# A change to a kernel

A Trainium2 kernel in Tile for eight cores. Each change is traced through the code before it is run; then its result is given, and at the end why.

## The inputs

From the reference program:

~~~python
kernel_name = 'mk_seq_postln_d1_jaxref_r8_69b791'
~~~

The reference program's inputs, by name, type and shape, before any split over the cores:

~~~text
L0_attn_x: bfloat16 [1, 1024, 256]
L0_attn_wq: bfloat16 [256, 256]
L0_attn_wk: bfloat16 [256, 64]
L0_attn_wv: bfloat16 [256, 64]
L0_attn_wo: bfloat16 [256, 256]
L0_ffn_router_weight: bfloat16 [16, 256]
L0_ffn_router_bias: bfloat16 [16]
L0_ffn_gate_up_proj: bfloat16 [16, 256, 512]
L0_ffn_gate_up_proj_bias: bfloat16 [16, 512]
L0_ffn_down_proj: bfloat16 [16, 256, 256]
L0_ffn_down_proj_bias: bfloat16 [16, 256]
~~~

## The kernel

This version passes the check below.

~~~python
import numpy as np
import ml_dtypes
from concourse import bass, mybir
from concourse.libnrt import PhysicalAddress, get_dma_mask_from_physical, logical_to_physical_core_id
F32 = mybir.dt.float32
BF16 = mybir.dt.bfloat16
ALU = mybir.AluOpType
ACTF = mybir.ActivationFunctionType
AX = mybir.AxisListType
ENG = mybir.EngineType
NEG = -30000.0
EPS = 1e-5
def input_shard_spec():
    return {}
def _tables():
    bf = ml_dtypes.bfloat16
    inv = 1.0 / 10000.0 ** (np.arange(0, 8, 2) / 8.0)
    pos = np.arange(192)[None, :] * inv[np.arange(8) % 4][:, None]
    cos, sin = np.cos(pos), np.sin(pos)
    ssin = sin.copy()
    ssin[:4] *= -1.0
    s = 1.0 / np.sqrt(8.0)
    tq = np.concatenate([cos, sin, cos, -ssin], 0)[:, 64:] * s
    tk = np.concatenate([cos, sin, ssin, cos], 0)
    tab = np.tile(np.concatenate([tq, tk], 1), (4, 1)).astype(np.float32)
    ident = np.eye(128).astype(bf)
    m = np.arange(32)
    band = lambda q, k: np.where((k >= q) & (k <= q + 64), 0.0, NEG)
    kk = np.concatenate([np.arange(32), np.arange(64, 96)])
    parts = np.zeros((8, 32, 640))
    parts[:, :, 0:128] = np.tile(np.eye(32), (1, 4))
    parts[:, :, 128:192] = band(m[:, None], kk[None, :])
    for hf in range(2):
        parts[:, :, 192 + 128 * hf : 320 + 128 * hf] = band(m[:, None] + 32 * hf, np.arange(128)[None, :])
    parts[0, 0, 448:480] = NEG
    parts[0, 1, 480:512] = NEG
    parts[:, 0, 576:640] = 1.0
    parts[:, 1, 576:608] = 1.0
    masks = np.tile(parts, (1, 4, 1)).reshape(8 * 128, 640)
    sel = np.zeros((8, 32, 4, 128))
    for r in range(4):
        sel[:, r, r] = 1.0
    sel[0, 4, :, 0:64] = NEG
    sel = np.tile(sel.reshape(8, 32, 512), (1, 4, 1)).reshape(8 * 128, 512)
    dcol = np.zeros((32, 16))
    dcol[0:16] = np.eye(16)
    dcol[16] = 1.0
    dcol = np.tile(dcol, (4, 1))
    return tab, np.concatenate([ident, dcol], 1).astype(bf), masks.astype(bf), sel.astype(bf)
def kernel(tc, ins, outs):
    nc = tc.nc
    x, wq, wk, wv, wo = (ins["L0_attn_" + n] for n in ("x", "wq", "wk", "wv", "wo"))
    rw, rb, gup, gub, dnp, dnb = (
        ins["L0_ffn_" + n]
        for n in ("router_weight", "router_bias", "gate_up_proj", "gate_up_proj_bias", "down_proj", "down_proj_bias")
    )
    out = outs[0]
    tab_d, ident_d, masks_d, sel_d = (
        nc.inline_tensor(a, name=n) for a, n in zip(_tables(), ("ropetab", "identtab", "masktab", "seltab"))
    )
    xf = x[0]
    pid_sp = nc.sync.partition_id()
    with (
        tc.sbuf_pool(name="one", bufs=1) as one,
        tc.sbuf_pool(name="rot", bufs=3) as rot,
        tc.psum_pool(name="ps", bufs=1) as ps,
    ):
        def bank(tag, shape, dtype, name):
            return ps.tile(shape, dtype, name=name, tag=tag)
        recv = one.tile([128, 8, 256], BF16, name="recv")
        mine = one.tile([128, 256], BF16, name="mine")
        cc_cm = tc.collective(replica_groups=[list(range(8))], shared_outs=[recv[:]], sems=1)
        cc = cc_cm.__enter__()
        ms = tc.manual_schedule(engines={ENG.PE, ENG.Activation, ENG.DVE, ENG.SP, ENG.Pool})
        ms.__enter__()
        def T(shape, dtype, name):
            return one.tile(shape, dtype, name=name)
        x_own = T([128, 256], BF16, "x_own")
        x_halo = T([64, 256], BF16, "x_halo")
        wq_s = T([128, 2, 256], BF16, "wq_s")
        wk_s = T([128, 2, 64], BF16, "wk_s")
        wv_s = T([128, 2, 64], BF16, "wv_s")
        idn = T([128, 144], BF16, "idn")
        ident, dcol = idn[:, 0:128], idn[:, 128:144]
        tabq = T([128, 128], F32, "tabq")
        tabk = T([128, 192], F32, "tabk")
        msk = T([128, 640], BF16, "msk")
        sel = T([128, 4, 128], BF16, "sel")
        wo_s = T([128, 2, 256], BF16, "wo_s")
        rw_s = T([16, 256], BF16, "rw_s")
        gub_s = T([128, 512], BF16, "gub_s")
        dnb_s = T([16, 256], BF16, "dnb_s")
        rb_s = T([1, 16], BF16, "rb_s")
        nc.scalar.dma_start(out=wq_s[:], in_=wq.rearrange("(k p) n -> p k n", p=128))
        nc.scalar.dma_start(out=idn[:], in_=ident_d[:, :])
        nc.scalar.dma_start(out=wk_s[:], in_=wk.rearrange("(k p) n -> p k n", p=128))
        nc.scalar.preload_act_table_set("natural_log_exp_and_others")
        nc.sync.dma_start(out=x_own[:], in_=xf[bass.ds(pid_sp * 128, 128), :])
        nc.sync.dma_start(out=x_halo[:], in_=xf[bass.ds((pid_sp * 128 + 960) % 1024, 64), :])
        nc.gpsimd.dma_start(out=tabq[:], in_=tab_d[:, 0:128])
        nc.gpsimd.dma_start(out=tabk[:], in_=tab_d[:, 128:320])
        nc.gpsimd.dma_start(out=wv_s[:], in_=wv.rearrange("(k p) n -> p k n", p=128))
        nc.sync.dma_start(out=msk[:], in_=masks_d[bass.ds(pid_sp * 128, 128), :])
        nc.sync.dma_start(out=sel[:], in_=sel_d[bass.ds(pid_sp * 128, 128), :].rearrange("p (r k) -> p r k", r=4))
        nc.gpsimd.dma_start(out=wo_s[:], in_=wo.rearrange("(k p) n -> p k n", p=128))
        nc.gpsimd.dma_start(out=rw_s[:], in_=rw[:, :])
        nc.gpsimd.dma_start(out=dnb_s[:], in_=dnb[:, :])
        nc.gpsimd.dma_start(out=rb_s[:], in_=rb[:].unsqueeze(0))
        scr = T([128, 512], BF16, "scr")
        nc.vector.memset(scr[:], 0.0)
        GRP = {(i, j): (i, 0, 4) for i in range(2) for j in range(4)}
        NM = {g: T([128, g[2] - g[1], 32], BF16, "NM%d%d" % g[:2]) for g in sorted(set(GRP.values()))}
        for t in NM.values():
            nc.vector.memset(t[:], 0.0)
            nc.vector.memset(t[0:64, :, 4:5], 1.0)
        eps_t = T([128, 1], F32, "eps_t")
        nc.vector.memset(eps_t[:], EPS)
        one_r = T([1, 128], BF16, "one_r")
        nc.vector.memset(one_r[:], 1.0)
        nc.vector.memset(gub_s[:], 0.0)
        nc.vector.memset(gub_s[:].rearrange("p (n two) -> p n two", two=2)[:, :, 1:2], 1.0)
        Va = T([128, 2, 8, 32], BF16, "Va")
        nc.gpsimd.memset(Va[:], 1.0)
        gu_t, dn_t = [], []
        for e in range(0, 16, 2):
            g = T([128, 2, 2, 512], BF16, f"gu{e}")
            d = T([128, 2, 2, 256], BF16, f"dn{e}")
            gu_t.append(g)
            dn_t.append(d)
            nc.sync.dma_start(out=g[:], in_=gup[e : e + 2].rearrange("e (p k) n -> p e k n", p=128))
            if e == 2:
                for b in range(4):
                    nc.sync.dma_start(out=gub_s[32 * b : 32 * b + 16, :], in_=gub[:, :])
            if e < 14:
                nc.sync.dma_start(out=d[:], in_=dnp[e : e + 2].rearrange("e (c p) n -> p e c n", p=128))
        def warm(dst, n, start=True):
            for _ in range(n):
                nc.tensor.matmul(
                    dst, scr[:, 0:128], scr[:, 0 : dst.shape[-1]], start=start, stop=True, skip_group_check=True
                )
        wm = bank("H", [128, 512], F32, "wm")
        warm(wm[:], 6)
        Wq4 = T([128, 2, 2, 4, 4, 4, 8], BF16, "Wq4")
        wq_v = wq_s[:].rearrange("p k (i j r d) -> p (k i) r j d", i=2, j=4, d=8)
        Wq4v = Wq4[:].rearrange("p k i r j s d -> p (k i) r j s d")
        Wk4 = T([128, 2, 8, 4, 8], BF16, "Wk4")
        wk_v = wk_s[:].rearrange("p k (g d) -> p (k g) d", d=8)
        Wk4v = Wk4[:].rearrange("p k g s d -> p (k g) s d")
        for s in range(4):
            nc.vector.tensor_copy(Wq4v[:, :, :, :, s, :], wq_v)
        nc.vector.tensor_copy(Wk4v[:, :, 0:2, :], wk_v.unsqueeze(2).to_broadcast([128, 16, 2, 8]))
        nc.vector.tensor_copy(Wk4v[:, :, 2:4, 0:4], wk_v[:, :, 4:8].unsqueeze(2).to_broadcast([128, 16, 2, 4]))
        nc.vector.tensor_copy(Wk4v[:, :, 2:4, 4:8], wk_v[:, :, 0:4].unsqueeze(2).to_broadcast([128, 16, 2, 4]))
        xo_p = bank("G", [128, 2, 128], BF16, "xo_p")
        for kc in range(2):
            nc.tensor.transpose(xo_p[:, kc, :], x_own[:, kc * 128 : kc * 128 + 128], ident)
        xT = T([128, 2, 192], BF16, "xT")
        xTo = T([128, 2, 128], BF16, "xTo")
        xTh = T([128, 2, 64], BF16, "xTh")
        nc.vector.tensor_copy(xTo[:], xo_p[:])
        nc.scalar.copy(xT[:, :, 64:192], xTo[:])
        xh_p = bank("F", [128, 2, 64], BF16, "xh_p")
        for kc in range(2):
            nc.tensor.transpose(xh_p[:, kc, :], x_halo[:, kc * 128 : kc * 128 + 128], ident[0:64, 0:64])
        nc.vector.tensor_copy(xTh[:], xh_p[:])
        nc.scalar.copy(xT[:, :, 0:64], xTh[:])
        identT, mq, hk = msk[:, 0:128], msk[:, 128:192], msk[:, 576:640]
        mt = msk[:, 192:448].rearrange("p (h k) -> p h k", h=2)
        hq = msk[:, 448:576]
        pj = [slice(32 * j, 32 * j + 32) for j in range(4)]
        sq, sqt, st = {}, {}, {}
        def sq_masks(i, js, tags):
            for j, tg in zip(js, tags):
                sqt[i, j] = bank(tg, [128, 512], F32, "sq")
                sq[i, j] = sqt[i, j][:, 0:384].rearrange("p (r k) -> p r k", r=4)
            for j in js:
                nc.tensor.matmul(
                    sq[i, j].rearrange("p r (t k) -> p r t k", k=32)[:, :, 0::2, :], identT[pj[j], :],
                    mq[pj[j], :].rearrange("p (t k) -> p t k", t=2).unsqueeze(1).to_broadcast([32, 4, 2, 32]),
                    start=True, stop=False, skip_group_check=True,
                )
            for j in js:
                p2 = slice(32 * j, 32 * j + 2)
                nc.tensor.matmul(
                    sq[i, j][:, :, 0:64], hq[p2, :], hk[p2, :].unsqueeze(1).to_broadcast([2, 4, 64]),
                    start=False, stop=False, skip_group_check=True,
                )
        def sq_scores(i, js):
            for r in range(4):
                for j in js:
                    for b in range(4):
                        nc.tensor.matmul(
                            sq[i, j][32 * b : 32 * b + 32, r, :], Qs[i][pj[j], r, 32 * b : 32 * b + 32],
                            Ks[i][pj[j], 32 * b : 32 * b + 96],
                            start=False, stop=(r == 3), skip_group_check=True, tile_position=(32 * j, 32 * b),
                        )
        def reduce(i, j):
            nc.vector.tensor_reduce(
                out=NM[GRP[i, j]][:, j - GRP[i, j][1], 0:4], in_=sq[i, j], axis=AX.X, op=ALU.max, negate=True
            )
        def st_masks(i, js, tags):
            for j, tg in zip(js, tags):
                st[i, j] = bank(tg, [128, 2, 4, 64], F32, "st")
            for hf in range(2):
                for j in js:
                    nc.tensor.matmul(
                        st[i, j][:].rearrange("p b r q -> p (b r) q")[:, :, 32 * hf : 32 * hf + 32], mt[pj[j], hf, :],
                        identT[pj[j], 0:32].unsqueeze(1).to_broadcast([32, 8, 32]),
                        start=(hf == 0), stop=False, skip_group_check=True,
                    )
        def st_scores(i, js):
            for b in range(2):
                for j in js:
                    nc.tensor.matmul(
                        st[i, j][:, b], Ks[i][pj[j], 64 * b : 64 * b + 128], Qs[i][pj[j], :, 64 * b : 64 * b + 64],
                        start=False, stop=False, skip_group_check=True,
                    )
        def st_shift(i, js):
            for r in range(4):
                for j in js:
                    nc.tensor.matmul(
                        st[i, j][:, :, r, :], sel[pj[j - GRP[i, j][1]], r, :],
                        NTs[GRP[i, j]][pj[j - GRP[i, j][1]], :].rearrange("p (b q) -> p b q", b=2),
                        start=False, stop=(r == 3), skip_group_check=True,
                    )
        def exp(i, j):
            Ps[i, j] = T([128, 2, 4, 64], BF16, f"Ps{i}{j}")
            nc.scalar.activation(Ps[i, j][:], st[i, j][:], ACTF.Exp)
        def av(i, j):
            for r in range(4):
                for b in range(2):
                    nc.tensor.matmul(
                        o_p[i][64 * b : 64 * b + 64, 4 * j + r, :], Ps[i, j][:, b, r, :],
                        Va[:, b, 4 * i + j, :], start=True, stop=True, skip_group_check=True,
                    )
        Ps, o_p, NTs = {}, {}, {}
        Ks = [T([128, 192], BF16, f"Ks{i}") for i in range(2)]
        Qs = [T([128, 4, 128], BF16, f"Qs{i}") for i in range(2)]
        def proj_k(i, dst):
            for kc in range(2):
                w = Wk4[:, kc, 4 * i : 4 * i + 4].rearrange("p g s d -> p (g s d)")
                for c0, c1, t in ((0, 64, xTh), (64, 192, xTo)):
                    nc.tensor.matmul(
                        dst[:, c0:c1], w, t[:, kc, :], start=(kc == 0 and c0 == 0), stop=(kc == 1),
                        skip_group_check=True,
                    )
        def proj_q(i, rs, dst):
            for n, r in enumerate(rs):
                for kc in range(2):
                    w = Wq4[:, kc, i, r].rearrange("p j s d -> p (j s d)")
                    nc.tensor.matmul(
                        dst[:, n, :], w, xTo[:, kc, :], start=(kc == 0), stop=(kc == 1), skip_group_check=True
                    )
        def tq(n):
            return tabq[:].unsqueeze(1).to_broadcast([128, n, 128])
        q0a = bank("E", [128, 2, 128], F32, "q0a")
        q0b = bank("G", [128, 2, 128], F32, "q0b")
        k0 = bank("F", [128, 192], F32, "k0")
        proj_q(0, (0, 1), q0a)
        proj_k(0, k0[:])
        proj_q(0, (2, 3), q0b)
        nc.vector.tensor_tensor(out=Qs[0][:, 0:2], in0=q0a[:], in1=tq(2), op=ALU.mult)
        nc.vector.tensor_tensor(out=Ks[0][:], in0=k0[:], in1=tabk[:], op=ALU.mult)
        nc.vector.tensor_tensor(out=Qs[0][:, 2:4], in0=q0b[:], in1=tq(2), op=ALU.mult)
        sq_masks(0, [0, 1, 2, 3], "ABCD")
        q1 = bank("E", [128, 4, 128], F32, "q1")
        proj_q(1, range(4), q1)
        nc.vector.tensor_tensor(out=Qs[1][:], in0=q1[:], in1=tq(4), op=ALU.mult)
        sq_scores(0, [0, 1, 2, 3])
        kv = bank("H", [128, 320], F32, "kv")
        proj_k(1, kv[:, 0:192])
        for b in range(2):
            for kc in range(2):
                nc.tensor.matmul(
                    kv[:, 192 + 64 * b : 256 + 64 * b], xT[:, kc, 64 * b : 64 * b + 128], wv_s[:, kc, :],
                    start=(kc == 0), stop=(kc == 1), skip_group_check=True,
                )
        def shift_t(g, tag):
            n = 32 * (g[2] - g[1])
            nt = bank(tag, [n, 128], BF16, "nt")
            nc.tensor.transpose(nt[:], NM[g][:].rearrange("p j c -> p (j c)"), ident)
            NTs[g] = T([n, 128], BF16, "NTs%d%d" % g[:2])
            return lambda: nc.vector.tensor_copy(NTs[g][:], nt[:])
        def sq_warm(i, j, n):
            warm(sqt[i, j][:, 384:512], n, False)
        nc.scalar.copy(Va[:, :, :, 0:8], kv[:, 192:320].rearrange("p (b g d) -> p b g d", b=2, d=8))
        reduce(0, 0)
        nc.vector.tensor_tensor(out=Ks[1][:], in0=kv[:, 0:192], in1=tabk[:], op=ALU.mult)
        reduce(0, 1)
        reduce(0, 2)
        reduce(0, 3)
        wm1 = bank("E", [128, 512], F32, "wm1")
        warm(wm1[:], 4)
        sq_masks(1, [0, 1, 2, 3], "EFGH")
        sq_scores(1, [0, 1, 2, 3])
        st_masks(0, [0, 1, 2], "ABC")
        st_scores(0, [0, 1, 2])
        nt_copy = shift_t((0, 0, 4), "D")
        reduce(1, 0)
        nt_copy()
        sq_warm(1, 3, 4)
        st_shift(0, [0, 1, 2])
        reduce(1, 1)
        reduce(1, 2)
        reduce(1, 3)
        st_masks(0, [3], "D")
        st_scores(0, [3])
        st_shift(0, [3])
        for j in range(4):
            exp(0, j)
        st_masks(1, [0, 1, 2], "EFG")
        nt_copy = shift_t((1, 0, 4), "A")
        nt_copy()
        st_scores(1, [0, 1, 2])
        st_masks(1, [3], "H")
        st_scores(1, [3])
        st_shift(1, [0, 1, 2, 3])
        o_p[0] = bank("B", [128, 16, 32], F32, "o0")
        for j in range(4):
            av(0, j)
        for j in range(4):
            exp(1, j)
        at_t = bank("D", [128, 512], F32, "at_p")
        at_p = at_t[:, 0:256]
        nc.tensor.matmul(at_p, ident, x_own[:], start=True, stop=False, skip_group_check=True)
        o_p[1] = bank("A", [128, 16, 32], F32, "o1")
        def at_warm(n):
            warm(at_t[:, 256:512], n, False)
        OT = [T([128, 128], BF16, f"OT{i}") for i in range(2)]
        def norm(i):
            rden = rot.tile([128, 16], F32, name="rden")
            nc.vector.reciprocal(rden[:], o_p[i][:, :, 8])
            On = T([128, 16, 8], BF16, f"On{i}")
            nc.vector.tensor_tensor(
                out=On[:], in0=o_p[i][:, :, 0:8], in1=rden[:].unsqueeze(2).to_broadcast([128, 16, 8]), op=ALU.mult
            )
            return On
        def proj_t(i, On, tag):
            ot_p = bank(tag, [128, 128], BF16, "ot_p")
            nc.tensor.transpose(ot_p[:], On[:].rearrange("p h d -> p (h d)"), ident)
            nc.vector.tensor_copy(OT[i][:], ot_p[:])
        def proj_o(i):
            nc.tensor.matmul(at_p, OT[i][:], wo_s[:, i, :], start=False, stop=(i == 1), skip_group_check=True)
        at_warm(1)
        On0 = norm(0)
        av(1, 0)
        av(1, 1)
        rwT = T([128, 2, 16], BF16, "rwT")
        rwv = rw_s[:].rearrange("e (p k) -> e k p", k=2)
        rwt_p = bank("C", [128, 2, 16], BF16, "rwt_p")
        for kc in range(2):
            nc.tensor.transpose(rwt_p[:, kc, :], rwv[:, kc], ident[0:16, 0:16])
        proj_t(0, On0, "E")
        av(1, 2)
        at_warm(1)
        av(1, 3)
        nc.scalar.copy(rwT[:], rwt_p[:])
        proj_o(0)
        at_warm(4)
        On1 = norm(1)
        proj_t(1, On1, "F")
        at_warm(2)
        proj_o(1)
        G, SETS, PE_BIAS = {}, ("EF", "GH", "AB"), (0, 1)
        gubv = gub_s[:].rearrange("p (c n two) -> p two c n", c=2, two=2)
        def gu_banks(p):
            G[p] = [bank(t, [128, 2, 2, 128], F32, f"gu_p{p}") for t in SETS[p % 3]]
        def bias():
            for p in PE_BIAS:
                gu_banks(p)
            for c in range(2):
                for p in PE_BIAS:
                    for k in range(2):
                        row = slice(64 * p + 32 * k, 64 * p + 32 * k + 17)
                        nc.tensor.matmul(
                            G[p][k][:, c], gubv[row, k, c],
                            dcol[row, 2 * p : 2 * p + 2].unsqueeze(2).to_broadcast([17, 2, 128]),
                            start=(c == 0), stop=False, skip_group_check=True,
                        )
        def gu_half(p, ty, logits=False):
            gw = gu_t[p][:].rearrange("p e k (c n two) -> p e k two c n", c=2, two=2)
            for ee in range(2):
                for kc in range(2):
                    if logits and ee == 0:
                        nc.tensor.matmul(lg, x2T[kc], rwT[:, kc, :], start=False, stop=(kc == 1), skip_group_check=True)
                    for c in range(2):
                        nc.tensor.matmul(
                            G[p][ty][:, c, ee], gw[:, ee, kc, ty, c], x2T[kc],
                            start=(p not in PE_BIAS and ee == 0 and kc == 0 and c == 0),
                            stop=(c == 1 and kc == 1), skip_group_check=True,
                        )
        def gate_up(p, logits=False):
            if p not in PE_BIAS:
                gu_banks(p)
            gu_half(p, 1, logits)
            gu_half(p, 0)
        def layernorm(dst, src):
            st6 = rot.tile([128, 6], F32, name="st6")
            nc.vector.bn_stats(st6[:], src)
            mv = rot.tile([128, 2], F32, name="mv")
            nc.vector.bn_aggr(mv[:], st6[:])
            rstd = rot.tile([128, 1], F32, name="rstd")
            nc.scalar.activation(rstd[:], mv[:, 1:2], ACTF.Ln, bias=eps_t[:])
            nc.scalar.activation(rstd[:], rstd[:], ACTF.Exp, scale=-0.5)
            cen = rot.tile([128, 256], F32, name="cen")
            nc.vector.tensor_scalar(out=cen[:], in0=src, scalar1=mv[:, 0:1], scalar2=None, op0=ALU.subtract)
            nc.vector.tensor_scalar(out=dst, in0=cen[:], scalar1=rstd[:], scalar2=None, op0=ALU.mult)
        x2 = T([128, 256], BF16, "x2")
        x2v = x2[:].rearrange("t (p k) -> t k p", k=2)
        bias()
        wm2 = bank("B", [128, 512], F32, "wm2")
        warm(wm2[:], 5)
        layernorm(x2[:], at_p)
        nc.scalar.preload_act_table_set("silu_and_others")
        lg_t = bank("C", [128, 80], F32, "lg")
        lg, gb_p = lg_t[:, 0:16], lg_t[:, 16:80].rearrange("p (a c e) -> p a c e", a=2, c=2)
        nc.tensor.matmul(lg, one_r[:], rb_s[:], start=True, stop=False, skip_group_check=True)
        for ty in range(2):
            for c in range(2):
                nc.tensor.matmul(
                    gb_p[:, ty, c], gubv[0:16, ty, c], ident[0:16, 0:16], start=False, stop=True, skip_group_check=True
                )
        x2T = []
        for kc in range(2):
            x2t_p = bank("AB"[kc], [128, 128], BF16, "x2t_p")
            nc.tensor.transpose(x2t_p[:], x2v[:, kc], ident)
            t = T([128, 128], BF16, f"x2T{kc}")
            nc.vector.tensor_copy(t[:], x2t_p[:])
            x2T.append(t[:])
        y_t = bank("D", [128, 512], F32, "y_p")
        y_p, sct_p = y_t[:, 0:256], y_t[0:16, 256:384]
        nc.tensor.matmul(y_p, ident, x2[:], start=True, stop=False, skip_group_check=True)
        gate_up(0, logits=True)
        gbT = T([128, 2, 16], F32, "gbT")
        ubT = T([128, 2, 16], F32, "ubT")
        nc.scalar.activation(gbT[:], gb_p[:, 0], ACTF.Copy, scale=1.702)
        nc.scalar.activation(ubT[:], gb_p[:, 1], ACTF.Copy, bias=1.0)
        gate_up(1)
        SILU_MAX = 1.702 * 7.0 / (1.0 + np.exp(-1.702 * 7.0))
        gs, uu, gc, uc, us, aa = {}, {}, {}, {}, {}, {}
        ACT_UP = {4: (1,), 5: (1,), 7: (0, 1)}
        def rt(name):
            return rot.tile([128, 2, 256], BF16, name=name)
        def psum_of(p, ty):
            return G[p][ty][:].rearrange("p c e t -> p c (e t)")
        def act_biased(p, ty, dst, cs):
            for ee in range(2):
                for c in cs:
                    e = 2 * p + ee
                    nc.scalar.activation(
                        dst[:, c, 128 * ee : 128 * ee + 128], G[p][ty][:, c, ee], ACTF.Identity if ty else ACTF.Silu,
                        bias=(ubT if ty else gbT)[:, c, e : e + 1], scale=1.0 if ty else 1.702,
                    )
        def act_u(p):
            uu[p] = rt("uu")
            if p in PE_BIAS:
                nc.scalar.copy(uu[p][:], psum_of(p, 1))
            else:
                act_biased(p, 1, uu[p], ACT_UP.get(p, ()))
        def act_g(p):
            gs[p] = rt("gs")
            if p in PE_BIAS:
                nc.scalar.activation(gs[p][:], psum_of(p, 0), ACTF.Silu, scale=1.702)
            else:
                act_biased(p, 0, gs[p], (0, 1))
        def dve_u(p):
            c0, c1 = 0, 2 - len(ACT_UP.get(p, ()))
            if c1:
                nc.vector.tensor_tensor(
                    out=uu[p][:, c0:c1].rearrange("p c (e t) -> p c e t", e=2), in0=G[p][1][:, c0:c1],
                    in1=ubT[:, c0:c1, 2 * p : 2 * p + 2].unsqueeze(3).to_broadcast([128, c1, 2, 128]), op=ALU.add,
                )
        def clip_u(p):
            uc[p] = rt("uc")
            nc.vector.tensor_scalar(out=uc[p][:], in0=uu[p][:], scalar1=-6.0, scalar2=8.0, op0=ALU.max, op1=ALU.min)
        def clip_g(p, t=slice(0, 256)):
            if t.start == 0:
                gc[p] = rt("gc")
            nc.vector.tensor_scalar(
                out=gc[p][:, :, t], in0=gs[p][:, :, t], scalar1=SILU_MAX, scalar2=1.0 / 1.702, op0=ALU.min, op1=ALU.mult
            )
        def score(p, eng):
            t, o = ((sB[0], 0), (sB[1], 0), (sB[2], 0), (sB[2], 2))[p] if p < 4 else (sBd, 2 * p - 8)
            us[p] = rt("us")
            eng.tensor_tensor(
                out=us[p][:], in0=uc[p][:],
                in1=t[:, o : o + 2, :].rearrange("p e t -> p (e t)").unsqueeze(1).to_broadcast([128, 2, 256]),
                op=ALU.mult,
            )
        def prod(p, t=slice(0, 256)):
            if t.start == 0:
                aa[p] = T([128, 2, 256], BF16, f"aa{p}")
            nc.vector.tensor_tensor(out=aa[p][:, :, t], in0=gc[p][:, :, t], in1=us[p][:, :, t], op=ALU.mult)
        def down(p):
            for ee in range(2):
                for c in range(2):
                    nc.tensor.matmul(
                        y_p, aa[p][:, c, 128 * ee : 128 * ee + 128], dn_t[p][:, ee, c, :], start=False,
                        stop=(p == 7 and ee == 1 and c == 1), skip_group_check=True,
                    )
        lgs = T([128, 16], F32, "lgs")
        nc.vector.tensor_copy(lgs[:], lg)
        top = T([128, 8], F32, "top")
        nc.vector.max(top[:], lgs[:])
        htop = T([128, 1], F32, "htop")
        nc.vector.tensor_scalar(out=htop[:], in0=top[:, 0:1], scalar1=-0.5, scalar2=None, op0=ALU.mult)
        th = T([128, 16], F32, "th")
        act_u(0)
        nc.scalar.activation(th[:], lgs[:], ACTF.Tanh, bias=htop[:], scale=0.5)
        keep = T([128, 16], F32, "keep")
        nc.vector.tensor_scalar(out=keep[:], in0=lgs[:], scalar1=top[:, 3:4], scalar2=None, op0=ALU.is_ge)
        den = T([128, 16], F32, "den")
        nc.vector.tensor_scalar(out=den[:], in0=th[:], scalar1=-1.0, scalar2=1.0, op0=ALU.mult, op1=ALU.add)
        num = T([128, 16], F32, "num")
        nc.vector.scalar_tensor_tensor(
            out=num[:], in0=th[:], scalar=1.0, in1=keep[:], op0=ALU.add, op1=ALU.mult
        )
        nc.vector.reciprocal(den[:], den[:])
        exm = T([128, 16], F32, "exm")
        ssum = T([128, 1], F32, "ssum")
        nc.vector.scalar_tensor_tensor(
            out=exm[:], in0=num[:], scalar=1.0, in1=den[:], op0=ALU.mult, op1=ALU.mult, accum_out=ssum[:]
        )
        nc.vector.reciprocal(ssum[:], ssum[:])
        sc = T([128, 16], BF16, "sc")
        nc.vector.tensor_scalar(out=sc[:], in0=exm[:], scalar1=ssum[:], scalar2=None, op0=ALU.mult)
        sB = [T([128, n, 128], BF16, f"sB{k}") for k, n in enumerate((2, 2, 4))]
        sBd = T([128, 8, 128], BF16, "sBd")
        sc_d = nc.dram_tensor("sc_d", [8, 128], BF16)
        def score_mm(dst, e0, n, start):
            for e in range(n):
                nc.tensor.matmul(
                    dst[:, 128 * e : 128 * e + 128], sc[:, e0 + e : e0 + e + 1].to_broadcast([128, 128]), ident,
                    start=start, stop=True, skip_group_check=True,
                )
        def score_cp(k, src):
            nc.scalar.copy(sB[k][:].rearrange("p e t -> p (e t)"), src)
        act_g(0)
        act_u(1)
        act_g(1)
        gu_banks(2)
        gu_half(2, 1)
        sb1 = bank("C", [128, 512], F32, "sb1")
        sct_p = sb1[0:16, 256:384]
        nc.tensor.matmul(sct_p, sc[:], ident, start=True, stop=True, skip_group_check=True)
        score_mm(sb1, 2, 2, True)
        sb0 = y_t[:, 256:512]
        score_mm(sb0, 0, 2, False)
        scT = T([16, 128], BF16, "scT")
        nc.scalar.copy(scT[:], sct_p)
        nc.sync.dma_start(out=sc_d[:, :], in_=scT[8:16, :])
        nc.sync.dma_start(out=dn_t[7][:], in_=dnp[14:16].rearrange("e (c p) n -> p e c n", p=128))
        nc.sync.dma_start(out=sBd[:], in_=sc_d[:, :].unsqueeze(0).to_broadcast([128, 8, 128]))
        score_cp(0, sb0)
        score_cp(1, sb1[:, 0:256])
        clip_u(0)
        clip_g(0)
        clip_u(1)
        clip_g(1)
        gu_half(2, 0)
        score(1, nc.gpsimd)
        act_u(2)
        dve_u(2)
        gu_banks(3)
        gu_half(3, 1)
        sb2 = bank("C", [128, 512], F32, "sb2")
        score_mm(sb2, 4, 4, True)
        act_g(2)
        score_cp(2, sb2[:])
        gu_half(3, 0)
        score(0, nc.vector)
        prod(0)
        clip_u(2)
        score(2, nc.gpsimd)
        prod(1)
        clip_g(2)
        act_g(3)
        act_u(3)
        down(0)
        dve_u(3)
        clip_u(3)
        score(3, nc.gpsimd)
        clip_g(3)
        prod(2)
        gate_up(4)
        act_u(4)
        act_g(4)
        down(1)
        for p in (4, 5, 6):
            dve_u(p)
            clip_u(p)
            score(p, nc.gpsimd)
            prod(p - 1)
            gate_up(p + 1)
            act_u(p + 1)
            clip_g(p)
            act_g(p + 1)
        clip_u(7)
        score(7, nc.vector)
        prod(6)
        halves = (slice(0, 128), slice(128, 256))
        for t in halves:
            clip_g(7, t)
        for t in halves:
            prod(7, t)
        nc.tensor.matmul(y_p, scT[:], dnb_s[:], start=False, stop=False, skip_group_check=True)
        for p in range(2, 8):
            down(p)
        nc.scalar.preload_act_table_set("natural_log_exp_and_others")
        layernorm(mine[:], y_p)
        nc.scalar.dma_start(out=out[0, 0:128, :], in_=mine[:])
        ms.__exit__(None, None, None)
        for arm in tc.SwitchCoreId([ENG.Pool, ENG.SP]):
            rank = arm.logical % 8
            if rank == 0:
                cc.wait_entry_barrier(synchronizes=[recv[:]])
                n = 0
                for r in range(1, 8):
                    src = logical_to_physical_core_id(arm.logical + r, arm.node_id_4)
                    n += bin(get_dma_mask_from_physical(src, int(arm) % 128)).count("1")
                cc.wait_inc(cc.sems[0], n, acquire=[recv[:]])
                nc.sync.dma_start(
                    out=out[0, 128:1024, :].rearrange("(r p) n -> p r n", p=128), in_=recv[:, 1:8, :]
                )
            else:
                dst = logical_to_physical_core_id(arm.logical - rank, arm.node_id_4)
                pa = PhysicalAddress.from_phys(dst, node_id=arm.node_id_4)
                cc.remote_dma(
                    recv[:, rank, :], mine[:], remote_sem=cc.sems[0], pid=pa.pnc, routing_id=pa.rid,
                    dma_engine_mask=get_dma_mask_from_physical(int(arm) % 128, dst),
                )
        cc_cm.__exit__(None, None, None)
~~~

## The check

Each version is built for the chip and then run in the instruction-level simulator with its race detector on. The run must end, and the outputs must be finite and agree with the reference within bounds. A version can fail by a data race, a semaphore race, a deadlock, NaN or inf, wrong values, a read of memory that it has not written, or a refusal by the build. The simulator fills memory that was never written with NaN and refuses most reads of bytes that still belong to an earlier tile. Tile gives a tile its slot at its first write; tiles of one tag take their slots in the order in which the code first writes them, while other ready work may be reordered; a deadlock over slots is found when the kernel is built.

## Change 1, to the kernel above

~~~diff
--- before.py
+++ after.py
@@ -108,7 +108,7 @@
         nc.gpsimd.dma_start(out=rb_s[:], in_=rb[:].unsqueeze(0))
         scr = T([128, 512], BF16, "scr")
         nc.vector.memset(scr[:], 0.0)
-        GRP = {(i, j): (i, 0, 4) for i in range(2) for j in range(4)}
+        GRP = {(i, j): (i, j & 2, (j & 2) + 2) for i in range(2) for j in range(4)}
         NM = {g: T([128, g[2] - g[1], 32], BF16, "NM%d%d" % g[:2]) for g in sorted(set(GRP.values()))}
         for t in NM.values():
             nc.vector.memset(t[:], 0.0)
@@ -127,7 +127,8 @@
             d = T([128, 2, 2, 256], BF16, f"dn{e}")
             gu_t.append(g)
             dn_t.append(d)
-            nc.sync.dma_start(out=g[:], in_=gup[e : e + 2].rearrange("e (p k) n -> p e k n", p=128))
+            if e < 14:
+                nc.sync.dma_start(out=g[:], in_=gup[e : e + 2].rearrange("e (p k) n -> p e k n", p=128))
             if e == 2:
                 for b in range(4):
                     nc.sync.dma_start(out=gub_s[32 * b : 32 * b + 16, :], in_=gub[:, :])
@@ -263,67 +264,85 @@
         nc.vector.tensor_tensor(out=Ks[0][:], in0=k0[:], in1=tabk[:], op=ALU.mult)
         nc.vector.tensor_tensor(out=Qs[0][:, 2:4], in0=q0b[:], in1=tq(2), op=ALU.mult)
         sq_masks(0, [0, 1, 2, 3], "ABCD")
-        q1 = bank("E", [128, 4, 128], F32, "q1")
-        proj_q(1, range(4), q1)
-        nc.vector.tensor_tensor(out=Qs[1][:], in0=q1[:], in1=tq(4), op=ALU.mult)
-        sq_scores(0, [0, 1, 2, 3])
+        q1a = bank("E", [128, 2, 128], F32, "q1a")
+        proj_q(1, (0, 1), q1a)
         kv = bank("H", [128, 320], F32, "kv")
         proj_k(1, kv[:, 0:192])
+        nc.vector.tensor_tensor(out=Qs[1][:, 0:2], in0=q1a[:], in1=tq(2), op=ALU.mult)
+        nc.vector.tensor_tensor(out=Ks[1][:], in0=kv[:, 0:192], in1=tabk[:], op=ALU.mult)
+        sq_scores(0, [0, 1, 2, 3])
+        q1b = bank("G", [128, 2, 128], F32, "q1b")
+        proj_q(1, (2, 3), q1b)
+        q1s = T([128, 2, 128], F32, "q1s")
+        nc.scalar.copy(q1s[:], q1b[:])
+        nc.gpsimd.tensor_tensor(out=Qs[1][:, 2:4], in0=q1s[:], in1=tq(2), op=ALU.mult)
+        va_p = bank("F", [128, 2, 64], F32, "va_p")
         for b in range(2):
             for kc in range(2):
                 nc.tensor.matmul(
-                    kv[:, 192 + 64 * b : 256 + 64 * b], xT[:, kc, 64 * b : 64 * b + 128], wv_s[:, kc, :],
+                    va_p[:, b], xT[:, kc, 64 * b : 64 * b + 128], wv_s[:, kc, :],
                     start=(kc == 0), stop=(kc == 1), skip_group_check=True,
                 )
-        def shift_t(g, tag):
-            n = 32 * (g[2] - g[1])
-            nt = bank(tag, [n, 128], BF16, "nt")
-            nc.tensor.transpose(nt[:], NM[g][:].rearrange("p j c -> p (j c)"), ident)
-            NTs[g] = T([n, 128], BF16, "NTs%d%d" % g[:2])
-            return lambda: nc.vector.tensor_copy(NTs[g][:], nt[:])
-        def sq_warm(i, j, n):
-            warm(sqt[i, j][:, 384:512], n, False)
-        nc.scalar.copy(Va[:, :, :, 0:8], kv[:, 192:320].rearrange("p (b g d) -> p b g d", b=2, d=8))
+        nc.scalar.copy(Va[:, :, :, 0:8], va_p[:].rearrange("p b (g d) -> p b g d", d=8))
+        def shift_t(g, dst):
+            nc.tensor.matmul(
+                dst, NM[g][:].rearrange("p j c -> p (j c)"), ident, start=False, stop=True, skip_group_check=True
+            )
+            NTs[g] = T([64, 128], BF16, "NTs%d%d" % g[:2])
+            return lambda: nc.vector.tensor_copy(NTs[g][:], dst)
+        def tail(i, j):
+            return sqt[i, j][0:64, 384:512]
         reduce(0, 0)
-        nc.vector.tensor_tensor(out=Ks[1][:], in0=kv[:, 0:192], in1=tabk[:], op=ALU.mult)
         reduce(0, 1)
+        wm1 = bank("E", [128, 512], F32, "wm1")
+        warm(wm1[:], 2)
+        sq_masks(1, [0, 1, 2, 3], "EFGH")
+        nt_copy = shift_t((0, 0, 2), tail(0, 3))
         reduce(0, 2)
+        nt_copy()
         reduce(0, 3)
-        wm1 = bank("E", [128, 512], F32, "wm1")
-        warm(wm1[:], 4)
-        sq_masks(1, [0, 1, 2, 3], "EFGH")
         sq_scores(1, [0, 1, 2, 3])
-        st_masks(0, [0, 1, 2], "ABC")
-        st_scores(0, [0, 1, 2])
-        nt_copy = shift_t((0, 0, 4), "D")
+        st_masks(0, [0, 1], "AB")
+        st_scores(0, [0, 1])
+        st_shift(0, [0, 1])
+        nt_copy = shift_t((0, 2, 4), tail(1, 3))
         reduce(1, 0)
         nt_copy()
-        sq_warm(1, 3, 4)
-        st_shift(0, [0, 1, 2])
         reduce(1, 1)
+        for j in range(2):
+            exp(0, j)
+        st_masks(0, [2, 3], "CD")
+        st_scores(0, [2, 3])
+        st_shift(0, [2, 3])
+        for j in range(2, 4):
+            exp(0, j)
+        o_p[0] = bank("A", [128, 16, 32], F32, "o0")
+        av(0, 0)
+        nt_copy = shift_t((1, 0, 2), tail(1, 2))
         reduce(1, 2)
+        nt_copy()
         reduce(1, 3)
-        st_masks(0, [3], "D")
-        st_scores(0, [3])
-        st_shift(0, [3])
-        for j in range(4):
-            exp(0, j)
-        st_masks(1, [0, 1, 2], "EFG")
-        nt_copy = shift_t((1, 0, 4), "A")
+        st_masks(1, [0, 1], "EF")
+        st_scores(1, [0, 1])
+        av(0, 1)
+        st_shift(1, [0, 1])
+        for j in range(2):
+            exp(1, j)
+        nt4 = bank("B", [128, 128], F32, "nt4")
+        warm(nt4[:], 2)
+        nt_copy = shift_t((1, 2, 4), nt4[0:64, :])
         nt_copy()
-        st_scores(1, [0, 1, 2])
-        st_masks(1, [3], "H")
-        st_scores(1, [3])
-        st_shift(1, [0, 1, 2, 3])
-        o_p[0] = bank("B", [128, 16, 32], F32, "o0")
-        for j in range(4):
-            av(0, j)
-        for j in range(4):
+        st_masks(1, [2, 3], "GH")
+        st_scores(1, [2, 3])
+        av(0, 2)
+        st_shift(1, [2, 3])
+        for j in range(2, 4):
             exp(1, j)
+        av(0, 3)
         at_t = bank("D", [128, 512], F32, "at_p")
         at_p = at_t[:, 0:256]
         nc.tensor.matmul(at_p, ident, x_own[:], start=True, stop=False, skip_group_check=True)
-        o_p[1] = bank("A", [128, 16, 32], F32, "o1")
+        o_p[1] = bank("B", [128, 16, 32], F32, "o1")
         def at_warm(n):
             warm(at_t[:, 256:512], n, False)
         OT = [T([128, 128], BF16, f"OT{i}") for i in range(2)]
@@ -549,8 +568,9 @@
         scT = T([16, 128], BF16, "scT")
         nc.scalar.copy(scT[:], sct_p)
         nc.sync.dma_start(out=sc_d[:, :], in_=scT[8:16, :])
+        nc.sync.dma_start(out=gu_t[7][:], in_=gup[14:16].rearrange("e (p k) n -> p e k n", p=128))
+        nc.sync.dma_start(out=sBd[:], in_=sc_d[:, :].unsqueeze(0).to_broadcast([128, 8, 128]))
         nc.sync.dma_start(out=dn_t[7][:], in_=dnp[14:16].rearrange("e (c p) n -> p e c n", p=128))
-        nc.sync.dma_start(out=sBd[:], in_=sc_d[:, :].unsqueeze(0).to_broadcast([128, 8, 128]))
         score_cp(0, sb0)
         score_cp(1, sb1[:, 0:256])
         clip_u(0)
~~~

### Trace

1. Hunks in order.
 - `GRP`: groups become (i,0,2) and (i,2,4). This gives four NM tiles [128,2,32], four NTs tiles [64,128], and row index `j - GRP[i, j][1]`.
 - Weight loop: the `gu_t[7]` load is skipped at e=14.
 - Attention: q1 splits into q1a (E) and q1b (G). New q1s in SBUF, a Pool multiply, and va_p (F); kv (H) keeps only K. `shift_t` is now a matmul into a `tail` of an sq bank (D, H, G) or nt4 (B). The sq/st/exp/av order is new; o0 moves to A and o1 to B.
 - Score section: `gu_t[7]`, sBd and `dn_t[7]` loads on SP, reordered.

2. GRP indices. `j & 2` gives 0,0,2,2, so the keys are (0,0,2), (0,2,4), (1,0,2), (1,2,4) and the names NM00, NM02, NM10, NM12 are distinct. For j=3, `reduce` writes `[:, 1, 0:4]`, inside extent 2. Each tile gets the zero memset and the ones in column 4. `st_shift` for j=3 uses `pj[1]` = rows 32:64 of NTs, which has 64 rows. `sel` holds four equal 32-row copies (`np.tile(..., (1, 4, 1))`), so copy 1 selects the same r and the same mask row 4. Values are unchanged.

3. The new transpose. `dst` = NM.T @ ident has lhsT [128,64], rhs [128,128] and out [64,128] fp32. bf16 values times a one-hot are exact, and the copy to bf16 NTs matches the old transpose. The fp32 matmul output is legal. NTs is written in full.

4. Do written bits spoil `start=False` in the tails? `sq_masks` opens each sq bank with `start=True` over 128 output partitions; the Trainium skill's PSUM page says that clears bits over the whole 2 KiB bank on the written quadrants. Masks and scores write only columns 0:384. Columns 384:512 therefore have clear bits, and the shift matmul overwrites.
 - tail(0,3), tail(1,3) and tail(1,2) are each used once, and `sq_warm`, which wrote there, is gone.
 - tail(1,3) and tail(1,2) come after `sq_masks(1, ...)`.
 - nt4: `warm(nt4[:], 2)` uses start=True and writes scr zeros, so the shift adds to 0. Correct.

5. Data order of shifts.
 - shift (0,0,2) follows `reduce(0, 1)` and its copy precedes `st_shift(0, [0, 1])`.
 - shift (0,2,4) follows `reduce(0, 3)` and its copy comes after `reduce(1, 0)`, before `st_shift(0, [2, 3])`.
 - shift (1,0,2) follows `reduce(1, 1)`; its copy precedes `st_shift(1, [0, 1])`.
 - shift (1,2,4) follows `reduce(1, 3)`; its copy precedes `st_shift(1, [2, 3])`.
 Every NTs entry exists in Python before use as well.

6. PE against DVE in one bank. tail(0,3) in D is written before `reduce(0, 3)`, which reads D; the copy reads the same tile. These are accesses to one tile, so Tile orders them by bank. The same holds for H and G.

7. Can slots deadlock under fixed engine order? By tag:
 - E: q0a, q1a, wm1, sq10, st10, ot_p. q1a's DVE reader is issued before wm1; `reduce(1, 0)` before st10; exp(1,0) before ot_p.
 - F: k0, va_p, sq11, st11, ot_p. The ACT copy into Va precedes sq11.
 - G: q0b, q1b, sq12, st12. The q1s copy precedes sq12; the tail copy and `reduce(1, 2)` precede st12.
 - H: wm, kv, sq13, st13. The Ks[1] product precedes sq13; the tail copy and `reduce(1, 3)` precede st13.
 - A: sq00, st00, o0. exp(0,0) precedes o0.
 - B: sq01, st01, nt4, o1, then wm2 after `norm(1)`. exp(0,1) precedes nt4 and the last copy precedes o1.
 - C: sq02, st02, rwt_p. D: sq03, st03, at_t; exp(0,3) precedes at_t.
 Every predecessor's last access is earlier in the code, so no wait points forward.

8. Cross-engine cycle check. PE at shift (0,0,2) waits for DVE `reduce(0, 1)`, which needs only sq_scores(0). `sq_scores(1)` waits for the Pool product into `Qs[1][:, 2:4]`, which waits for the ACT copy of q1b, which waits for earlier PE work. Within the `manual_schedule` region, Pool has only loads and the Va memset in front. ACT reaches the copy before any exp. It closes.

9. Pool operands: q1s (SBUF fp32, copied by ACT) and tabq (SBUF); output bf16 SBUF. No PSUM operand, so the rule against GpSimd in PSUM holds. q1s is fully written first.

10. va_p and the q1 halves. For va_p, b=0 completes kc 0 and 1 before b=1's start clears the bits, so nothing later accumulates on b=0. q1a and q1b follow the same pattern. kv: the start at kc=0, c0=0 clears the bank, then columns 64:192 overwrite, then kc=1 adds. va_p rearranged `p b (g d)` matches the Va slice [128,2,8,8].

11. o0 and o1. Each `av` matmul is start=True, stop=True on its own columns; nothing accumulates. `av(0, 3)` precedes `norm(0)`, and `av(1, ...)` follows the o1 tile, whose B slot is free after the nt4 copy.

12. Row tiles. st(0,2) in bank C: masks and scores use rows 64:96, while the shift now uses `pj[0]`, rows 0:32. Could these two PE writes collide? The PSUM page warns that writes from different row tiles of one tiling mode into one bank and quadrant can collide, and queue order does not stop it. The last score for j=2 (b=1) is followed by one score for j=3 and then the j=2 shift on row tile 0. A hardware hazard is therefore plausible here and for st(0,3), st(1,2), st(1,3). The sums are written in issue order if PE matmuls are executed one after another; the Trainium skill states that matmuls start and complete in program order. Whether the simulator models overlap of row tiles is not shown by the printed lines. This stays open as the main risk.

13. SP loads. `gu_t[7]` is loaded after scT's store; its first reader is `gate_up(7)`, later in the code. scT depends only on earlier routing work, so no cycle forms. sBd still follows the sc_d write through the tracked DRAM tensor, and `dn_t[7]` precedes `down(7)`. Each load still occurs once.

14. Space: q1s adds 1 KiB and the NTs tiles 512 B per partition, small beside the SBUF limit. PSUM keeps eight tags; every new tile is at most one bank.

15. Weighing: values, bits, slots and engine order all close. The riskiest new access is the shift into the sq tails, closed by the `start=True` of `sq_masks`. The one unclosed point is step 12: different row tiles into one st bank, possible rather than certain, which would show as a bank conflict. The forecast is a pass.

Verdict before the run: it passes the check (chance of passing: 70 in 100).

### Result

The version failed with a data race.

~~~text
concourse.bass_interp.WorkerRaceCondition: Worker process crashed during simulation: 1 (exit code 1), 2 (exit code 1), 3 (exit code 1), 4 (exit code 1), 5 (exit code 1), 6 (exit code 1), 7 (exit code 1), 8 (exit code 1)
Worker 1 raised bass_rust.PsumBankConflict: PSUM bank conflict (core 0): PE WRITE(st_464) and the earlier PE WRITE(st_464) both use PSUM bank 6, partitions 0-31, and nothing orders them: the earlier instruction is PE instruction #418 and engine PE is only synchronized with PE instructions through #404. PSUM collision: two Tensor Engine matmuls from different row tiles (stationary operands at SBUF partitions 64 and 0, tiling mode 32x128) write the same PSUM bank quadrant (partitions 0-127 and 0-127) without ordering. The PE array runs different row tiles of one tiling mode concurrently; on trn2 [cut]
Prior Instruction I-472 :  PE Matmult out=[dt.float32@st_464_set+256:[[512, 128], [1, 256]]] in=[dt.bfloat16@Qs0_229_set+32832:[[512, 32], [128, 4], [1, 64]], dt.bfloat16@Ks0_227_set+12352:[[192, 32], [1, 128]]] start_tensor_calc=False stop_tensor_calc=False tile_size=(32, 128) tile_position=(64, 0) ldweights=False  layer=timed_kernel
Current Instruction I-474 :  PE Matmult wait:S[DVE_88]>=34 out=[dt.float32@st_464_set:[[512, 128], [256, 2], [1, 64]]] in=[dt.bfloat16@NTs02_456_set:[[128, 32], [1, 128]], dt.bfloat16@sel_121_set:[[512, 32], [1, 128]]] start_tensor_calc=False stop_tensor_calc=False tile_size=(32, 128) tile_position=(0, 0) ldweights=False  layer=timed_kernel
Prior Instruction Traceback:
File "kernel.py", line 315, in kernel
st_scores(0, [2, 3])
File "kernel.py", line 215, in st_scores
nc.tensor.matmul(
~~~

## Trying a fix

Step 12 found this fault. I-472, the b=1 score of st(0,2) in bank 6, reads stationary rows from partition 64; I-474, its r=0 shift, reads from partition 0. The new `GRP` causes it through `pj[j - GRP[i, j][1]]`; group rows must stay at `pj[j]`.

~~~diff
--- before.py
+++ after.py
@@ -221,6 +221,6 @@
                 for j in js:
                     nc.tensor.matmul(
-                        st[i, j][:, :, r, :], sel[pj[j - GRP[i, j][1]], r, :],
-                        NTs[GRP[i, j]][pj[j - GRP[i, j][1]], :].rearrange("p (b q) -> p b q", b=2),
+                        st[i, j][:, :, r, :], sel[pj[j], r, :],
+                        NTs[GRP[i, j]][pj[j], :].rearrange("p (b q) -> p b q", b=2),
                         start=False, stop=(r == 3), skip_group_check=True,
                     )
@@ -285,12 +285,14 @@
                 )
         nc.scalar.copy(Va[:, :, :, 0:8], va_p[:].rearrange("p b (g d) -> p b g d", d=8))
-        def shift_t(g, dst):
+        def shift_t(g, full):
+            rows = slice(32 * g[1], 32 * g[2])
+            dst = full[rows, :]
             nc.tensor.matmul(
                 dst, NM[g][:].rearrange("p j c -> p (j c)"), ident, start=False, stop=True, skip_group_check=True
             )
-            NTs[g] = T([64, 128], BF16, "NTs%d%d" % g[:2])
-            return lambda: nc.vector.tensor_copy(NTs[g][:], dst)
+            NTs[g] = T([128, 128], BF16, "NTs%d%d" % g[:2])
+            return lambda: nc.vector.tensor_copy(NTs[g][rows, :], dst)
         def tail(i, j):
-            return sqt[i, j][0:64, 384:512]
+            return sqt[i, j][:, 384:512]
         reduce(0, 0)
         reduce(0, 1)
@@ -331,5 +333,5 @@
         nt4 = bank("B", [128, 128], F32, "nt4")
         warm(nt4[:], 2)
-        nt_copy = shift_t((1, 2, 4), nt4[0:64, :])
+        nt_copy = shift_t((1, 2, 4), nt4[:])
         nt_copy()
         st_masks(1, [2, 3], "GH")
~~~

Masks, scores and shifts of each st bank now share row tile 32*j, for both heads groups. Groups (0,2,4) and (1,2,4) land on partitions 64:128, a 64-column output placement that `av` already uses. Tail bits are clear there too, and nt4 holds zeros. Free-dimension space is unchanged; only written NTs rows are read. The remaining risk is a later fault that the early stop hid. Chance of passing: 85 in 100.

The patched version passed the check.

The run confirms that the patched version passes the check; it was not run on a chip. The patch cures the fault by bringing masks, scores and shifts of each st bank back onto one row tile. It adds no wait and gives up no part of the change. The try's "must stay at `pj[j]`" is stricter than the rule: a wait that orders each shift after the scores in its bank would also meet it. The shared `st_shift` lines also mend st(0,3), st(1,2) and st(1,3), though no run reported those banks alone.

## Why change 1 failed

The deciding rule comes from the message and the PSUM page: matmuls of different row tiles of one tiling mode run concurrently, and software must order their writes to one bank quadrant. Before the change `(i, 0, 4)` made the subtraction 0, so masks, scores and shift all used `pj[j]`. The PSUM page measured this hazard on trn2 (error 1004 at 4 or more fp32 columns, wrong sums at 1 or 2), so a chip is at risk too.

The trace in hindsight. Step 12 found the right pair of matmuls and the right warning, then leaned on "matmuls start and complete in program order" and left the checker's view open.

That order does not answer the warning. The TensorE page itself shows matmuls of different row tiles overlapping, their starts about 4 ns apart, and the PSUM page leaves the ordering of their writes to software. Nor does the shift's wait on DVE help: the copy that feeds NTs depends on `reduce` and an earlier transposing matmul, not on `st_scores(0, [2, 3])`. The printed operands therefore decided the conflict.

Step 15 called it "possible rather than certain" and still forecast a pass. It also said that engine order closes, and it named the shift into the sq tails the riskiest new access, against step 12's own "main risk". The tails' addresses changed in the patched version only in partitions, and the run passed.

Step 2 closed with "Values are unchanged", which is true of values but passes over the moved start partition, the very thing that sets the row tile. Step 7's lists for G and F omit the earlier `xo_p` and `xh_p`; that does not alter its finding.

To carry over. When a change re-indexes the partition slice of a matmul's operands, compare its row tile with every other matmul that writes the same PSUM bank quadrant. TensorE program order does not separate different row tiles of one tiling mode; such writes need one row tile, different bank quadrants, or a wait or an explicit drain between them.
